# A change to a kernel

A Trainium2 kernel in raw Bass. Each change is traced through the code before it is run; then its result is given, and at the end why.

## The inputs

The reference program's inputs, by name, type and shape:

~~~text
x: float32 [2, 256, 48, 48]
L0_conv_ln_g: float32 [256]
L0_conv_ln_b: float32 [256]
L0_conv_skip_scale: float32 [1]
L0_conv_proj_W: float32 [256, 256]
L0_conv_proj_b: float32 [256]
L0_conv_in_W: float32 [64, 128]
L0_conv_conv_W: float32 [128, 1, 3, 3]
L0_conv_conv_b: float32 [128]
L0_conv_x_proj_W: float32 [4, 36, 128]
L0_conv_dt_W: float32 [4, 128, 4]
L0_conv_dt_b: float32 [4, 128]
L0_conv_A_logs: float32 [512, 16]
L0_conv_Ds: float32 [512]
L0_conv_onorm_g: float32 [128]
L0_conv_onorm_b: float32 [128]
L0_conv_out_W: float32 [128, 64]
L1_ffn_gate_w: float32 [256, 8]
L1_ffn_gate_b: float32 [8]
L1_ffn_W1: float32 [8, 256, 512]
L1_ffn_b1: float32 [8, 512]
L1_ffn_W2: float32 [8, 512, 256]
L1_ffn_b2: float32 [8, 256]
~~~

## The kernel

This version passes the check below. Parts that the changes do not touch are left out, as marked.

~~~python
import math
from contextlib import ExitStack
import concourse.bass as bass
from concourse import mybir
F32 = mybir.dt.float32
BF16 = mybir.dt.bfloat16
F32R = mybir.dt.float32r
U32 = mybir.dt.uint32
I32 = mybir.dt.int32
ALU = mybir.AluOpType
ACT = mybir.ActivationFunctionType
AX = mybir.AxisListType
B, C, H, W = 2, 256, 48, 48
L = H * W
NT = B * L
BR = 4
U = B * BR
DM = C // BR
D = 128
K = 4
R, N = 4, 16
WC = 768
NCH = L // WC
# ... lines 24 to 29 stand in the diff
NB = WC // 128
FLIP, HEAT = 10, 2
TT = 384
NTT = NT // TT
TPI = L // TT
KB = NT // 128
E, HF = 8, 512
HB = HF // 128
TILES = 2 * NT // 128 + E - 1
FAR = 8192
BROWS = 40
ROUND = 12582912.0
class Space:
    def __init__(self, nc, ctx, tag):
        self.nc, self.ctx, self.tag = nc, ctx, tag
    def sb(self, name, shape, dt=F32):
        return self.ctx.enter_context(self.nc.sbuf_tensor(f"{self.tag}_{name}", shape, dt))
    def ps(self, name, shape, dt=F32):
        return self.ctx.enter_context(self.nc.psum_tensor(f"{self.tag}_{name}", shape, dt))
    def sem(self, name):
        return self.nc.alloc_semaphore(f"{self.tag}_{name}")
def products(pe, out, highs, lows, start, stop):
    (wh, xh), (wl, xl) = highs, lows
    pe.matmul(out, wl, xh, start=start, stop=False)
    pe.matmul(out, wh, xl, start=False, stop=False)
    return pe.matmul(out, wh, xh, start=False, stop=stop)
# ... lines 56 to 64 stand in the diff
        a_log = s.sb("a_log", [D, K, N])
        a_exp = s.sb("a_exp", [D, K, N])
# ... lines 67 to 83 stand in the diff
        loads.append((keep["out_W"][:, :], w["out_W"]))
        loads.append((keep["ln_g"][:, :], w["ln_g"].rearrange("(h p) -> p h", h=2)))
        loads.append((keep["ln_b"][:, :], w["ln_b"].rearrange("(h p) -> p h", h=2)))
        loads.append((keep["proj_b"][:, :], w["proj_b"].rearrange("(h p) -> p h", h=2)))
        loads.append((keep["proj_W"][:, :, :], w["proj_W"].rearrange("(h p) n -> p h n", h=2)))
        loads.append((keep["skip"][:, :], w["skip_scale"].partition_broadcast(64)))
        loads.append((a_log[:, :, :], w["A_logs"].rearrange("(k d) n -> d k n", k=K)))
        n_loads = len(loads)
        block = ctx.enter_context(nc.Block())
        @block.sync
# ... lines 94 to 101 stand in the diff
            pool.memset(keep["ones"][:, :], 1.0).then_inc(pool_set, 1)
            pool.memset(keep["eps"][:, :], 1e-5).then_inc(pool_set, 1)
            pool.memset(keep["ln_2_20"][:, :], 20 * math.log(2.0))
            pool.memset(sel_f32[:, :, :], 0.0).then_inc(ones_set, 1)
            pool.wait_ge(ones_set, 2)
            pool.affine_select(out=keep["ident"][:, :], in_=keep["ident"][:, :], compare_op=ALU.not_equal,
                               fill=1.0, base=0, pattern=[[-1, 128]], channel_multiplier=1).then_inc(ident_set, 1)
            for part in range(2):
                pool.wait_ge(ident_set, part + 1)
                v = sel_f32[:, :, :]
                pool.affine_select(out=v, in_=v, compare_op=ALU.not_equal, fill=1.0, base=-N * part,
                                   pattern=[[-1, N], [0, 128]], channel_multiplier=1).then_inc(ident_set, 1)
            pool.wait_ge(ident_set, 3)
            pool.tensor_copy(keep["b_sel"][:, :, :], sel_f32[:, :, :])
# ... lines 116 to 150 stand in the diff
        s = Space(nc, ctx, tag)
        x = s.sb("x", [128, LN, 2, TT])
        xc = s.sb("xc", [128, LN, 2, TT])
        sq = s.sb("sq", [128, LN, 2, TT])
        sd = s.sb("sd", [128, LN, TT])
        rs = s.sb("rs", [128, LN, TT])
        ps_m = s.ps("ps_m", [128, LN, 512])
# ... lines 158 to 166 left out
        def _(sp):
            for ln in range(LN):
                sp.sem_inc(link[ln], 1)
                sp.sem_inc(gone[ln], 16)
            with sp.Fori(0, B) as b:
                with sp.Fori(0, TPI // LN) as i:
                    for ln in range(LN):
                        sp.wait_ge(link[ln], b * (STEP * TPI // LN) + i * STEP + 1)
                        sp.dma_start(x[:, ln, :, :], sv[b, i * LN + ln]).then_inc(came[ln], 16)
                    for ln in range(LN):
                        sp.wait_ge(link[ln], b * (STEP * TPI // LN) + i * STEP + STEP + 1)
# ... lines 178 to 194 left out
        def _(dve):
            with dve.Fori(0, NTT // LN) as i:
                for ln in range(LN):
                    dve.wait_ge(link[ln], i * STEP + 2)
                    mean = ps_m[:, ln, 0:TT].unsqueeze(1).to_broadcast([128, 2, TT])
                    dve.tensor_tensor(xc[:, ln, :, :], x[:, ln, :, :], mean, ALU.subtract).then_inc(link[ln], 1)
                for ln in range(LN):
                    dve.wait_ge(link[ln], i * STEP + 7)
                    inv = rs[:, ln, :].unsqueeze(1).to_broadcast([128, 2, TT])
                    dve.tensor_tensor(xc[:, ln, :, :], xc[:, ln, :, :], inv, ALU.mult).then_inc(link[ln], 1)
        @block.scalar
        def _(act):
            with act.Fori(0, NTT // LN) as i:
# ... lines 208 to 211 left out
                for ln in range(LN):
                    act.wait_ge(link[ln], i * STEP + 5)
                    act.activation(sd[:, ln, :], ps_v[:, ln, 0:TT], ACT.Ln, bias=keep["eps"][:, 0:1]).then_inc(link[ln], 1)
                for ln in range(LN):
                    act.wait_ge(link[ln], i * STEP + 6)
                    act.activation(rs[:, ln, :], sd[:, ln, :], ACT.Exp, scale=-0.5).then_inc(link[ln], 1)
                for ln in range(LN):
                    act.wait_ge(link[ln], i * STEP + 8)
                    for h in range(2):
                        last = act.activation(sq[:, ln, h, :], xc[:, ln, h, :], ACT.Identity,
                                              scale=keep["ln_g"][:, h:h + 1], bias=keep["ln_b"][:, h:h + 1])
                    last.then_inc(link[ln], 1)
def turned(x, at, size):
    return x.rearrange("p (w h) -> p h w", h=H)[:, at // W:(at + size) // W, :]
def like(x, view):
    return x if len(view.shape) == 2 else x.rearrange("p (a b) -> p a b", b=W)
# ... lines 228 to 455 stand in the diff
        ring = lambda name, n, shape=(128, WC), dt=F32: [s.sb(f"{name}{i}", list(shape), dt) for i in range(n)]
        CR, SR, PR, HR, DR, WR = 6, 2, 3, 6, 4, 2
        dd = ring("dd", 2, (128, 2, WC))
        cut = ring("cut", 2, dt=F32R)
        c_rep, b_rep = ring("c_rep", CR), ring("b_rep", SR)
        da, bu = ring("da", DR), ring("bu", SR)
        rows = ring("rows", 2, (N, WC))
        du_t = ring("du_t", 2, (128, WC + NB * N))
        warm = ring("warm", WR, (128, NB, 128))
        h, hc, y = ring("h", N), ring("hc", HR), ring("y", 2)
        ps_p = [s.ps(f"ps_p{i}", [128, 1024]) for i in range(PR)]
        ps_y = s.ps("ps_y", [128, 1024])
# ... lines 468 to 471 left out
        cut_clear, spread_done, ex_done, mult_done, bu_done, scan_done, hc_done, sum_done, y_taken = (
            s.sem(x) for x in ("cut_clear", "spread_done", "ex_done", "mult_done", "bu_done", "scan_done", "hc_done", "sum_done", "y_taken"))
# ... lines 474 to 490 left out
        def _(sp):
            def load_step(u, st, tile0):
# ... lines 493 to 495 left out
                sp.dma_start(dd[st % 2][:, :, :], P["dd"][u, k, cn]).then_inc(dd_here[st % 2], 16)
                sp.dma_start(cut[st % 2][0:2 * N, :].bitcast(F32), P["cut"][u, k, :, :, cn * WC:cn * WC + WC].rearrange("a n l -> (a n) l")).then_inc(dd_here[st % 2], 16)
# ... lines 498 to 508 left out
            def unit(u, first, last):
                for t in range(TILES):
                    st, n = divmod(t, N)
                    k, cn, _, _ = steps[st]
                    at = u * TILES + t
# ... lines 514 to 556 left out
        def _(pe):
# ... lines 558 to 582 left out
            def turn(u, t, first, last):
                slot_free(u, place(t), first, last)
                w = warm_at(t)
                pe.wait_ge(warm_done, u * NW + w + 1)
                for b in range(NB):
                    mm = pe.transpose(ps_p[place(t) % PR][:, b * 128:b * 128 + 128], warm[w % WR][:, b, :], keep["ident"][:, :])
                mm.then_inc(turned_done, 1)
# ... lines 590 to 623 left out
        def _(act):
# ... lines 625 to 634 left out
            def heat(u, t, first):
# ... lines 636 to 640 left out
                for b in range(NB):
                    at = WC + b * N + n
                    last = act.activation(warm[w % WR][:, b, :], du_t[st % 2][:, b * 128:b * 128 + 128], ACT.Identity,
                                          scale=du_t[st % 2][:, at:at + 1])
                last.then_inc(warm_done, 1)
            def unit(u, first, last):
                for t in range(TILES):
# ... lines 648 to 667 left out
                    if n in SOFT:
                        dst = ps_p[place(t) % PR][:, 0:WC]
# ... lines 670 to 676 left out
                    else:
                        dst = da[cool_at(t) % DR][:, :]
# ... lines 679 to 693 left out
        def _(dve):
# ... lines 695 to 701 left out
            def scan(u, t, first):
# ... lines 703 to 718 left out
                at = 0 if back else WC - 1
# ... lines 720 to 737 left out
        def _(pool):
            def drive(u, t, first):
                st, n = divmod(t, N)
                f = soft_at(t)
                pool.wait_ge(dd_here[st % 2], u * (48 * STEP // 2) + 48 * (st // 2) + 48)
                pool.wait_ge(b_here[f % SR], u * (16 * NS // SR) + 16 * (f // SR) + 16)
                if not (first and f < SR):
                    tile = next(x for x in range(-TILES, TILES) if x % N in SOFT and soft_at(x) == f - SR)
                    pool.wait_ge(scan_done, u * TILES + tile + 1 + 3)
                pool.tensor_tensor(bu[f % SR][:, :], dd[st % 2][:, 1, :], b_rep[f % SR][:, :], ALU.mult).then_inc(bu_done, 1)
# ... lines 748 to 770 left out
def merge_phase(nc, P, keep):
    LN = 6
    LAST = 13
    with ExitStack() as ctx:
# ... lines 775 to 777 left out
        xs = s.sb("xs", [128, 2, L])
# ... lines 779 to 817 left out
        def _(dve):
            with dve.Fori(0, U // 2) as i:
                for k in range(2):
                    dve.wait_ge(came[k], i * (16 * (K + 2)) + 16 * (K + 2))
                    for g in range(TL):
                        base = i * (2 * PU) + (k * PU + g * LAST + PU + 1)
                        for ln in range(LN):
                            at = (g * LN + ln) * TT
                            dve.wait_ge(link[ln], base)
                            dve.tensor_tensor(a[ln][:, :], y4[:, k, 0, at:at + TT], y4[:, k, 2, at:at + TT], ALU.add).then_inc(link[ln], 1)
                        for ln in range(LN):
                            at = (g * LN + ln) * TT
                            dve.wait_ge(link[ln], base + 1)
                            dve.scalar_tensor_tensor(yy[ln][:, :], xs[:, k, at:at + TT], keep["d_sum"][:, 0:1],
                                                     a[ln][:, :], ALU.mult, ALU.add).then_inc(link[ln], 1)
# ... lines 833 to 843 left out
                        for ln in range(LN):
                            at = (g * LN + ln) * TT
# ... lines 846 to 864 left out
        def _(act):
            with act.Fori(0, U // 2) as i:
                for k in range(2):
                    for g in range(TL):
# ... lines 869 to 878 left out
                        for ln in range(LN):
                            act.wait_ge(link[ln], base + 10)
                            act.activation(ya[ln][:, :], yy[ln][:, :], ACT.Identity, scale=keep["onorm_g"][:, 0:1],
                                           bias=keep["onorm_b"][:, 0:1]).then_inc(link[ln], 1)
# ... lines 883 to 902 left out
        at = lambda x, i, ln: x[:, :, bass.ds(i * (LN * TT) + ln * TT, TT)]
# ... lines 904 to 1003 left out
        hi_done, lo_done = s.sem("hi_done"), s.sem("lo_done")
# ... lines 1005 to 1072 left out
        ps_b = s.ps("ps_b", [128, LN, 512])
# ... lines 1074 to 1080 left out
        at = lambda x, i, ln: x[:, :, bass.ds(i * (LN * TT) + ln * TT, TT)]
# ... lines 1082 to 1180 left out
def gate_phase(nc, P, w, keep, xl, we):
    with ExitStack() as ctx:
        s = Space(nc, ctx, "gate")
        raw = [s.sb(f"raw{i}", [128, 2 * HF]) for i in range(2)]
        rows = s.sb("rows", [BROWS, HF + C])
        gw = s.sb("gw", [128, 2, E])
        gb = s.sb("gb", [128, E])
        xt = [s.sb(f"xt{i}", [128, 2, C]) for i in range(2)]
        small = lambda name, n=E, dt=F32: s.sb(name, [128, KB, n], dt)
        lg, top, dif = (small(n) for n in ("lg", "top", "dif"))
# ... lines 1191 to 1193 left out
        one = s.sb("one", [128, 2, KB, E])
# ... lines 1195 to 1199 left out
        ident = s.sb("ident", [128, 2, KB])
# ... lines 1201 to 1211 left out
        ps_c = s.ps("ps_c", [128, 2, 512])
        ps_r = s.ps("ps_r", [128, 2, 512])
        ps_i = s.ps("ps_i", [128, 512])
        loaded, gate_full, step_done, ex_done = s.sem("loaded"), s.sem("gate_full"), s.sem("step_done"), s.sem("ex_done")
# ... lines 1216 to 1231 left out
        def _(sp):
# ... lines 1233 to 1239 left out
            def weights(n):
                src, parts, _, _ = srcs[n]
# ... lines 1242 to 1253 left out
        def _(pool):
# ... lines 1255 to 1264 left out
            for n in range(2 * E):
                _, _, hi, lo = srcs[n]
# ... lines 1267 to 1296 left out
        def _(act):
            def cut(n):
                _, parts, hi, _ = srcs[n]
                act.wait_ge(raw_here[n % 2], 16 * (n // 2 + 1))
                act.activation(hi, raw[n % 2][:, :], ACT.Copy).then_inc(hi_cut, 1)
# ... lines 1302 to 1316 left out
        def _(dve):
            dve.wait_ge(rows_cut, 1)
            dve.tensor_tensor(we["rows"][32:32 + E, :], rows[32:32 + E, :], we["rows"][32:32 + E, :].bitcast(F32), ALU.subtract)
# ... lines 1320 to 1344 left out
            for c in range(2):
                at = iota[:, 0:KB]
# ... lines 1347 to 1377 left out
            for c in range(2):
                v = tot[:, :, c, :].rearrange("p e j -> p j e")
                last = dve.tensor_tensor(v, v, ps_r[:, c, 0:KB * E].rearrange("p (j e) -> p j e", e=E), ALU.add)
            last.then_inc(rank_done, 1)
            dve.wait_ge(rank_done, 9)
            for c in range(2):
                v = tot[:, :, c, :].rearrange("p e j -> p j e")
                last = dve.tensor_tensor(one[:, c, :, :], one[:, c, :, :], v, ALU.mult)
# ... lines 1386 to 1422 left out
            dve.tensor_copy(we["to"][:, :], ids[:, :])
def expert_phase(nc, P, keep, acc, we, out):
    with ExitStack() as ctx:
        s = Space(nc, ctx, "moe")
        ring = lambda name, n, shape, dt=F32: [s.sb(f"{name}{i}", shape, dt) for i in range(n)]
# ... lines 1428 to 1444 left out
        ov = out.rearrange("b (h p) y x -> b p h (y x)", h=2)
# ... lines 1446 to 1471 left out
        def _(sp):
# ... lines 1473 to 1476 left out
            def load(t):
                if t >= 2:
                    sp.wait_ge(both_done, BL * (t - 1))
                for c in range(2):
                    at = 1 + FAR * c + t * TT
# ... lines 1482 to 1579 left out
        def _(dve):
# ... lines 1581 to 1590 left out
            for i in range(TILES):
# ... lines 1592 to 1597 left out
                dve.tensor_tensor(v(h_lo[i % 2]), ps_t[i % 2][:, :], v(h_hi[i % 2]).bitcast(F32), ALU.subtract).then_inc(hl_done, 1)
            move_y(TILES - 1)
            def join(t):
                for a in range(BL):
                    dve.wait_ge(first_done, BL * t + a + 1)
                    v = yb[t % 2][:, 0, a, :]
                    dve.scalar_tensor_tensor(v, yb[t % 2][:, 1, a, :], we["v"][:, t * BL + a, 1:2], v, ALU.mult, ALU.add).then_inc(both_done, 1)
            def add(t):
                dve.wait_ge(acc_here, 16 * NTT)
                dve.wait_ge(back_done, t + 1)
                for h in range(2):
                    v = acc[:, h, t * TT:t * TT + TT]
                    last = dve.tensor_tensor(v, v, (ps_x if h == 0 else ps_h)[t % 2][:, 0:TT], ALU.add)
# ... lines 1611 to 1616 left out
def conv_attn_hybrid_kernel(nc, x, w0, w1, out):
    dram = lambda name, shape, dt=F32: nc.dram_tensor(name, shape, dt).ap()
    P = {
# ... lines 1620 to 1625 left out
        "z": dram("z_dram", (B, C, L)),
        "zn": dram("zn_dram", (B, C, L)),
        "x1": dram("x1_dram", (NTT, 128, 2, TT)),
        "x2": dram("x2_dram", (NTT, 128, 2, TT)),
        "xt": dram("xt_dram", (1 + NT, C)),
        "y2": dram("y2_dram", (2 * FAR + 1 + TILES * 128, C)),
    }
    with ExitStack() as ctx:
        s = Space(nc, ctx, "keep")
        shapes = {
            "ident": [128, 128], "ones_c": [128, 128], "ones": [128, 128], "eps": [128, 1], "ln_2_20": [128, 1],
            "ln_g": [128, 2], "ln_b": [128, 2], "proj_b": [128, 2], "proj_W": [128, 2, C],
# ... lines 1638 to 1645 stand in the diff
        with nc.cleanup_on_exit(), ExitStack() as mamba:
# ... lines 1647 to 1652 stand in the diff
            scan_phase(nc, P, keep)
            merge_phase(nc, P, keep)
        norm_phase(nc, "norm1", P["z"], P["zn"], keep)
        o_t = s.sb("o_t", [128, 2, NT])
        with ExitStack() as attn:
            f_hi, f_lo = (attn.enter_context(nc.sbuf_tensor(n, [128, 2, NT], F32R)) for n in ("f_hi", "f_lo"))
# ... lines 1659 to 1664 left out
        we["rows"], we["sel"] = s.sb("rows", [BROWS, HF + C], F32R), s.sb("sel", [BROWS, TILES])
# ... lines 1666 to 1686 left out
~~~

## The check

Each version is built for the chip and then run in the instruction-level simulator with its race detector on. The run must end, and the outputs must be finite and agree with the reference within bounds. A version can fail by a data race, a semaphore race, a deadlock, NaN or inf, wrong values, a read of memory that it has not written, or a refusal by the build. The simulator fills memory that was never written with NaN and refuses most reads of bytes that still belong to an earlier tile.

## Change 1, to the kernel above

~~~diff
--- before.py
+++ after.py
@@ -24,6 +24,8 @@
 HW_ = WC // 2
 STEPS = K * NCH
 PAIRS = 2
+STACK = 104
+PIECE = 512
 SOFT = (4, 12)
 WARM = (1, 3, 6, 8, 10, 13, 15)
 HARD = tuple(n for n in range(N) if n not in SOFT + WARM)
@@ -56,9 +58,8 @@
 def setup_phase(nc, P, w, keep):
     with ExitStack() as ctx:
         s = Space(nc, ctx, "setup")
-        dts_rows = s.sb("dts_rows", [R, K, D])
-        dtw_t = s.sb("dtw_t", [R, K, D])
-        bc_rows = s.sb("bc_rows", [2 * N, K, D])
+        dt_raw = s.sb("dt_raw", [STACK, K, D])
+        x_rows = s.sb("x_rows", [R + 2 * N, K, D])
         conv_taps = s.sb("conv_taps", [128, D, 9])
         in_w2 = s.sb("in_w2", [128, D])
         ds4 = s.sb("ds4", [D, K])
@@ -67,17 +68,19 @@
         sel_f32 = s.sb("sel_f32", [128, N, 128])
         ps_w = s.ps("ps_w", [128, 4, 512])
         loaded, ones_set, ident_set = s.sem("loaded"), s.sem("ones_set"), s.sem("ident_set")
-        weff_ps, bc_ps, exp_done, a_done = s.sem("weff_ps"), s.sem("bc_ps"), s.sem("exp_done"), s.sem("a_done")
-        pool_set, dve_done = s.sem("pool_set"), s.sem("dve_done")
+        bc_ps, exp_done, a_done = s.sem("bc_ps"), s.sem("exp_done"), s.sem("a_done")
+        pool_set, dt_clear, dt_here, dt_cut = s.sem("pool_set"), s.sem("dt_clear"), s.sem("dt_here"), s.sem("dt_cut")
         loads = []
-        loads.append((dts_rows[:, :, :], w["x_proj_W"][:, 0:R, :].rearrange("k c d -> c k d")))
-        loads.append((dtw_t[:, :, :], w["dt_W"].rearrange("k d r -> r k d")))
-        loads.append((bc_rows[:, :, :], w["x_proj_W"][:, R:, :].rearrange("k c d -> c k d")))
+        loads.append((x_rows[:, :, :], w["x_proj_W"].rearrange("k c d -> c k d")))
+        late = [(dt_raw[40:41, :, :], w["dt_b"].rearrange("(a k) d -> a k d", a=1))]
+        for r in range(2):
+            for at in (32, 96):
+                for k in (2 * r, 2 * r + 1):
+                    late.append((dt_raw[at + R * r:at + R * r + R, k, :], w["dt_W"][k].rearrange("d r -> r d")))
         for half in range(2):
             loads.append((in_w2[64 * half:64 * half + 64, :], w["in_W"]))
         loads.append((conv_taps[:, :, :], w["conv_W"].rearrange("d a y x -> (a d) (y x)").partition_broadcast(128)))
         loads.append((ds4[:, :], w["Ds"].rearrange("(k d) -> d k", k=K)))
-        loads.append((keep["dt_b"][:, :], w["dt_b"].rearrange("k d -> d k")))
         loads.append((keep["conv_b"][:, :], w["conv_b"].rearrange("(d a) -> d a", a=1)))
         loads.append((keep["onorm_g"][:, :], w["onorm_g"].rearrange("(d a) -> d a", a=1)))
         loads.append((keep["onorm_b"][:, :], w["onorm_b"].rearrange("(d a) -> d a", a=1)))
@@ -94,8 +97,12 @@
         def _(sp):
             for dst, src in loads:
                 sp.dma_start(dst, src, allow_slow_non_contiguous=True).then_inc(loaded, 16)
+            sp.wait_ge(dt_clear, 1)
+            for dst, src in late:
+                sp.dma_start(dst, src, allow_slow_non_contiguous=True).then_inc(dt_here, 16)
         @block.gpsimd
         def _(pool):
+            pool.memset(dt_raw[:, :, :], 0.0).then_inc(dt_clear, 1)
             pool.memset(keep["ident"][:, :], 0.0).then_inc(ones_set, 1)
             pool.memset(keep["ones_c"][:, :], 1.0 / C).then_inc(pool_set, 1)
             pool.memset(keep["ones_d"][:, :], 1.0 / D).then_inc(pool_set, 1)
@@ -116,35 +123,36 @@
         @block.tensor
         def _(pe):
             pe.wait_ge(loaded, 16 * n_loads)
+            pe.wait_ge(ident_set, 1)
             for k in range(K):
-                mm = pe.matmul(ps_w[:, k, 0:D], dts_rows[:, k, :], dtw_t[:, k, :], start=True, stop=True)
-            mm.then_inc(weff_ps, 1)
-            pe.wait_ge(ident_set, 1)
-            pe.wait_ge(dve_done, 1)
-            for k in range(K):
-                mm = pe.transpose(ps_w[:, k, 256:256 + 2 * N], bc_rows[:, k, :], keep["ident"][0:2 * N, 0:2 * N])
+                mm = pe.transpose(ps_w[:, k, 0:R + 2 * N], x_rows[:, k, :], keep["ident"][0:R + 2 * N, 0:R + 2 * N])
             mm.then_inc(bc_ps, 1)
         @block.scalar
         def _(act):
             act.wait_ge(loaded, 16 * n_loads)
             act.activation(a_exp[:, :, :], a_log[:, :, :], ACT.Exp).then_inc(exp_done, 1)
+            act.wait_ge(dt_here, 16 * len(late))
+            act.activation(keep["w_dt"][:, :, :], dt_raw[:, :, :], ACT.Copy).then_inc(dt_cut, 1)
         @block.vector
         def _(dve):
-            dve.wait_ge(weff_ps, 1)
-            dve.tensor_copy(keep["w_eff"][:, :, :], ps_w[:, :, 0:D]).then_inc(dve_done, 1)
             dve.wait_ge(exp_done, 1)
             dve.wait_ge(pool_set, 4)
+            dve.memset(keep["w_bc"][:, :, :], 0.0)
             dve.tensor_scalar(keep["a_neg"][:, :, :], a_exp[:, :, :], -1.0, None, ALU.mult).then_inc(a_done, 1)
-            for dy in range(3):
+            for dx in range(3):
                 for half in range(2):
                     p = slice(64 * half, 64 * half + 64)
-                    dve.tensor_tensor(keep["w_pair"][p, dy, :], in_w2[p, :], conv_taps[p, :, 3 * dy + half], ALU.mult)
-                dve.tensor_tensor(keep["w_one"][:, dy, :], in_w2[0:64, :], conv_taps[0:64, :, 3 * dy + 2], ALU.mult)
+                    dve.tensor_tensor(keep["w_pair"][p, dx, :], in_w2[p, :], conv_taps[p, :, 3 * half + dx], ALU.mult)
+                dve.tensor_tensor(keep["w_one"][:, dx, :], in_w2[0:64, :], conv_taps[0:64, :, 6 + dx], ALU.mult)
             dve.tensor_reduce(keep["d_sum"][:, :], ds4[:, :], AX.X, ALU.add)
             dve.wait_ge(bc_ps, 1)
-            for r in range(2):
-                dve.tensor_copy(keep["w_bc"][:, :, :].rearrange("d p (b r n) -> d r p b n", b=2, r=2)[:, r],
-                                ps_w[:, 2 * r:2 * r + 2, 256:256 + 2 * N].rearrange("d p (b n) -> d p b n", b=2))
+            for p in range(PAIRS):
+                for k in range(2):
+                    d = p + 2 * k
+                    for to, at, n in ((N * k, R, N), (2 * N + R * k, 0, R), (4 * N + N * k, R + N, N)):
+                        dve.tensor_copy(keep["w_bc"][:, p, to:to + n], ps_w[:, d, at:at + n])
+            dve.wait_ge(dt_cut, 1)
+            dve.tensor_tensor(keep["w_dt_lo"][:, :, :], dt_raw[0:64, :, :], keep["w_dt"][0:64, :, :].bitcast(F32), ALU.subtract)
 def norm_phase(nc, tag, src, dst, keep):
     LN = 6
     with ExitStack() as ctx:
@@ -228,228 +236,275 @@
 def delta_phase(nc, P, keep):
     with ExitStack() as ctx:
         s = Space(nc, ctx, "delta")
-        pad = s.sb("pad", [128, 2, H + 2, W + 2])
-        xs = [s.sb(f"xs{i}", [128, L]) for i in range(2)]
+        img = [s.sb(f"img{i}", [128, L + 2 * W]) for i in range(2)]
+        xs = [s.sb(f"xs{i}", [128, L]) for i in range(3)]
         xt = [s.sb(f"xt{i}", [128, L]) for i in range(2)]
-        ring = lambda name: [s.sb(f"{name}{i}", [128, WC]) for i in range(3)]
-        mag, pos, lg, dm = ring("mag"), ring("pos"), ring("lg"), ring("dm")
-        dd = [s.sb(f"dd{i}", [128, 2, WC]) for i in range(3)]
-        bc = [s.sb(f"bc{i}", [4 * N, L]) for i in range(2)]
-        b_hi = [s.sb(f"b_hi{i}", [2 * N, L], F32R) for i in range(2)]
-        b_lo = [s.sb(f"b_lo{i}", [2 * N, L], F32R) for i in range(2)]
-        ps_a = [s.ps(f"ps_a{i}", [128, 2, 512]) for i in range(3)]
-        ps_b = s.ps("ps_b", [4 * N, 512])
-        ps_c = s.ps("ps_c", [128, 512])
-        cleared, x_done, xt_done = s.sem("cleared"), s.sem("x_done"), s.sem("xt_done")
-        img_here = [s.sem("img_here0"), s.sem("img_here1")]
-        xs_out = [s.sem("xs_out0"), s.sem("xs_out1")]
-        a_full, b_full, b_taken, c_full, c_taken = (s.sem(x) for x in ("a_full", "b_full", "b_taken", "c_full", "c_taken"))
-        mag_done, ex_done, lg_done, hi_done = (s.sem(x) for x in ("mag_done", "ex_done", "lg_done", "hi_done"))
-        dm_done, co_done, sm_done, delta_done = (s.sem(x) for x in ("dm_done", "co_done", "sm_done", "delta_done"))
-        du_done, lo_done = s.sem("du_done"), s.sem("lo_done")
-        dd_out = [s.sem(f"dd_out{i}") for i in range(3)]
+        bc = [s.sb(f"bc{i}", [6 * N, L]) for i in range(2)]
+        cut = [s.sb(f"cut{i}", [STACK, L], F32R) for i in range(2)]
+        mag = [s.sb(f"mag{i}", [128, PIECE]) for i in range(3)]
+        de = [s.sb(f"de{i}", [128, 2 * L]) for i in range(2)]
+        du = [s.sb(f"du{i}", [128, 2 * L]) for i in range(2)]
+        ps_a = [s.ps(f"ps_a{i}", [128, PIECE]) for i in range(3)]
+        ps_e = [s.ps(f"ps_e{i}", [128, PIECE]) for i in range(3)]
+        ps_b = s.ps("ps_b", [128, PIECE])
+        ps_c = s.ps("ps_c", [128, PIECE])
+        cleared, ones_set, xs_ready, xt_ready = s.sem("cleared"), s.sem("ones_set"), s.sem("xs_ready"), s.sem("xt_ready")
+        img_here = [s.sem(f"img_here{i}") for i in range(2)]
+        xs_out = [s.sem(f"xs_out{i}") for i in range(3)]
         bc_out = [s.sem(f"bc_out{i}") for i in range(2)]
+        dd_out = [s.sem(f"dd_out{i}") for i in range(2)]
+        a_full, b_full, c_full, c_taken = (s.sem(x) for x in ("a_full", "b_full", "c_full", "c_taken"))
+        even_taken, odd_taken, hi_done, lo_done = (s.sem(x) for x in ("even_taken", "odd_taken", "hi_done", "lo_done"))
+        mag_done, ex_done, dm_done, co_done, v_done = (s.sem(x) for x in ("mag_done", "ex_done", "dm_done", "co_done", "v_done"))
+        ln_done, de_done, du_done = (s.sem(x) for x in ("ln_done", "de_done", "du_done"))
         block = ctx.enter_context(nc.Block())
-        UP = U // 2
-        Q = STEPS
+        G = U * PAIRS
+        IG = 2 * L // PIECE
+        CG = 2 * NCH
+        LOGS = 3
+        SLOTS = (0, 1, 3, 4, 6, 7)
         src = P["xn"].rearrange("b (r c) l -> (b r) c l", r=BR)
-        halves = lambda x: x[:, :].rearrange("p (a b) -> p a b", a=2)
-        order = [(p + 2 * r, c) for p in range(PAIRS) for r in range(2) for c in range(NCH)]
         bcd = P["bc"].rearrange("u (r p) b n l -> u p b r n l", p=PAIRS)
         cutd = P["cut"].rearrange("u (r p) a n l -> u p a r n l", p=PAIRS)
+        def spans(i):
+            lo, hi = i * PIECE, i * PIECE + PIECE
+            if hi <= L or lo >= L:
+                return [(lo // L, lo % L, 0, PIECE)]
+            return [(0, lo, 0, L - lo), (1, 0, L - lo, PIECE)]
+        def blocks_for(i):
+            return min(TPI, -(-min(L, i * PIECE + PIECE) // TT))
+        def conv_block(g, i):
+            u, p = divmod(g, PAIRS)
+            unit = u + 1 if p == 0 else u + 2
+            return (unit, (3 if p == 0 else 0) + i // 3) if unit < U else None
+        def proj_block(g, i):
+            return (g + 1, SLOTS.index(i)) if i in SLOTS and g + 1 < G else None
         @block.sync
         def _(sp):
-            def load_image(n, k):
-                img = src[n].rearrange("c (h w) -> c h w", h=H)
-                for half in range(2):
-                    sp.dma_start(pad[64 * half:64 * half + 64, k, 1:H + 1, 1 - half:W + 1 - half], img).then_inc(img_here[k], 16)
-            def keep_bc(u, unit, p):
-                sp.wait_ge(b_taken, unit * Q + 6 * p + 6 + 1)
+            def load_image(u):
+                if u >= 2:
+                    sp.wait_ge(c_full, TPI * (u - 2) + TPI)
+                sp.dma_start(img[u % 2][0:64, W:W + L], src[u]).then_inc(img_here[u % 2], 16)
+                sp.dma_start(img[u % 2][64:128, 0:L], src[u]).then_inc(img_here[u % 2], 16)
+            def store_xs(u):
+                sp.wait_ge(xs_ready, u + 1)
+                sp.dma_start(P["xs"][u], xs[u % 3][:, :]).then_inc(xs_out[u % 3], 16)
+            def store_bc(g):
+                u, p = divmod(g, PAIRS)
+                sp.wait_ge(even_taken, 3 * g + 3)
+                sp.wait_ge(lo_done, TPI * g + TPI)
                 for b in range(2):
-                    sp.dma_start(bcd[u, p, b], bc[p][32 * b:32 * b + 32, :]).then_inc(bc_out[p], 16)
-                sp.wait_ge(lo_done, unit * PAIRS + p + 1)
-                for a, cut in enumerate((b_hi, b_lo)):
-                    sp.dma_start(cutd[u, p, a], cut[p][:, :].bitcast(F32)).then_inc(bc_out[p], 16)
-            def pair(i, last):
-                for k in range(2):
-                    unit = i * 2 + k
-                    sp.wait_ge(x_done, unit + 1)
-                    sp.dma_start(P["xs"][i * 2 + k], xs[k][:, :]).then_inc(xs_out[k], 16)
-                    if not last:
-                        load_image(i * 2 + (k + 2), k)
-                    for q, (d, c) in enumerate(order):
-                        t = k * Q + q
-                        sp.wait_ge(du_done, unit * Q + q + 2)
-                        sp.dma_start(P["dd"][i * 2 + k, d, c], dd[t % 3][:, :, :]).then_inc(dd_out[t % 3], 16)
-                        if q == 8:
-                            keep_bc(i * 2 + k, unit, 0)
-                    keep_bc(i * 2 + k, unit, 1)
+                    sp.dma_start(bcd[u, p, b], bc[g % 2][64 * b:64 * b + 32, :]).then_inc(bc_out[g % 2], 16)
+                for a in range(2):
+                    sp.dma_start(cutd[u, p, a], cut[g % 2][64 * a:64 * a + 32, :].bitcast(F32)).then_inc(bc_out[g % 2], 16)
+            def store_dd(g):
+                u, p = divmod(g, PAIRS)
+                for j in range(CG):
+                    r, c = divmod(j, NCH)
+                    sp.wait_ge(du_done, CG * g + j + 1)
+                    for k, x in enumerate((de, du)):
+                        sp.dma_start(P["dd"][u, p + 2 * r, c, :, k, :], x[g % 2][:, j * WC:j * WC + WC]).then_inc(dd_out[g % 2], 16)
             sp.wait_ge(cleared, 1)
+            load_image(0)
+            load_image(1)
+            store_xs(0)
+            load_image(2)
+            store_bc(0)
+            for g in range(G):
+                u, p = divmod(g, PAIRS)
+                if g:
+                    store_dd(g - 1)
+                if g + 1 < G:
+                    store_bc(g + 1)
+                if p == 0 and u + 1 < U:
+                    store_xs(u + 1)
+                    if u + 3 < U:
+                        load_image(u + 3)
+            store_dd(G - 1)
             for k in range(2):
-                load_image(k, k)
-            with sp.Fori(0, UP - 1) as i:
-                pair(i, False)
-            pair(UP - 1, True)
+                sp.wait_ge(dd_out[k], 32 * CG * (G // 2))
+                sp.wait_ge(bc_out[k], 64 * (G // 2))
             for k in range(3):
-                sp.wait_ge(dd_out[k], 16 * (U * Q // 3) + 16)
-            for k in range(2):
-                sp.wait_ge(bc_out[k], 64 * U + 64)
-                sp.wait_ge(xs_out[k], 16 * UP + 16)
+                sp.wait_ge(xs_out[k], 16 * ((U + 2 - k) // 3))
         @block.tensor
         def _(pe):
-            def convolve(unit, k, t):
+            def convolve(unit, t, first, last):
                 o = ps_c[:, 0:TT]
+                ov = o.rearrange("p (r w) -> p r w", w=W)
+                iv = img[unit % 2][:, :].rearrange("p (r w) -> p r w", w=W)
                 r0 = t * (TT // W)
-                pe.wait_ge(c_taken, unit * TPI + t + 1)
-                for dy in range(3):
-                    rows = slice(r0 + dy, r0 + dy + TT // W)
-                    pe.matmul(o, keep["w_pair"][:, dy, :], pad[:, k, rows, 0:W], start=dy == 0, stop=False)
-                    mm = pe.matmul(o, keep["w_one"][:, dy, :], pad[0:64, k, rows, 2:W + 2], start=False, stop=dy == 2)
-                mm.then_inc(c_full, 1)
-            def pair(i, last):
-                for k in range(2):
-                    unit = i * 2 + k
-                    pe.wait_ge(x_done, unit + 1)
-                    for q, (d, c) in enumerate(order):
-                        x = xs[k] if q < 6 else xt[k]
-                        if q == 6:
-                            pe.wait_ge(xt_done, unit + 1)
-                        pe.wait_ge(delta_done, unit * Q + q + 1)
-                        for h in range(2):
-                            at = c * WC + h * HW_
-                            mm = pe.matmul(ps_a[(k * Q + q) % 3][:, h, 0:HW_], keep["w_eff"][:, d, :], x[:, at:at + HW_], start=True, stop=True)
-                        mm.then_inc(a_full, 1)
-                        pe.wait_ge(b_taken, unit * Q + q + 1)
-                        at = (q % 6) * HW_
-                        pe.matmul(ps_b[:, 0:HW_], keep["w_bc"][:, q // 6, :], x[:, at:at + HW_], start=True, stop=True).then_inc(b_full, 1)
-                        if q % 2 == 1 and not (last and k):
-                            if q == 1:
-                                pe.wait_ge(img_here[(k + 1) % 2], i * 32 + 32 * k + 32)
-                            convolve(unit + 1, (k + 1) % 2, q // 2)
-            pe.wait_ge(img_here[0], 32)
+                RB = TT // W
+                if first == 0:
+                    if t == 0:
+                        pe.wait_ge(img_here[unit % 2], 32 * (unit // 2) + 32)
+                    pe.wait_ge(c_taken, unit * TPI + t)
+                taps = [(dx, one) for dx in (1, 0, 2) for one in range(2)]
+                for n in range(first, last):
+                    dx, one = taps[n]
+                    a, b = max(0, 1 - dx), min(W, W + 1 - dx)
+                    if one:
+                        lhs, rows, x = keep["w_one"][:, dx, :], slice(r0 + 2, r0 + 2 + RB), iv[0:64]
+                    else:
+                        lhs, rows, x = keep["w_pair"][:, dx, :], slice(r0, r0 + RB), iv
+                    mm = pe.matmul(ov[:, :, a:b], lhs, x[:, rows, a + dx - 1:b + dx - 1], start=n == 0, stop=n == 5)
+                if last == 6:
+                    mm.then_inc(c_full, 1)
+            def project(g, b):
+                u, p = divmod(g, PAIRS)
+                m = TPI * g + b
+                if b == 0:
+                    if p == 0:
+                        pe.wait_ge(xs_ready, u + 1)
+                    else:
+                        pe.wait_ge(xt_ready, u + 1)
+                if m:
+                    pe.wait_ge(lo_done, m)
+                    pe.wait_ge(even_taken, (m + 1) // 2)
+                x = xs[u % 3] if p == 0 else xt[u % 2]
+                pe.matmul(ps_b[0:6 * N, 0:TT], keep["w_bc"][:, p, :], x[:, b * TT:b * TT + TT], start=True, stop=True).then_inc(b_full, 1)
+            def expand(g, i):
+                n = g * IG + i
+                pe.wait_ge(hi_done, TPI * g + blocks_for(i))
+                pe.wait_ge(lo_done, TPI * g + blocks_for(i))
+                if n >= 3:
+                    pe.wait_ge(v_done, n - 2)
+                for r, at, a, b in spans(i):
+                    d = g % PAIRS + 2 * r
+                    pe.matmul(ps_a[n % 3][:, a:b], keep["w_dt"][:, d, :], cut[g % 2][:, at:at + b - a], start=True, stop=False)
+                    mm = pe.matmul(ps_a[n % 3][:, a:b], keep["w_dt_lo"][:, d, :], cut[g % 2][0:64, at:at + b - a], start=False, stop=True)
+                mm.then_inc(a_full, 1)
             for t in range(TPI):
-                convolve(0, 0, t)
-            with pe.Fori(0, UP - 1) as i:
-                pair(i, False)
-            pair(UP - 1, True)
+                convolve(0, t, 0, 6)
+            for t in range(3):
+                convolve(1, t, 0, 6)
+            pe.wait_ge(ones_set, 2)
+            for b in range(TPI):
+                project(0, b)
+            for g in range(G):
+                for i in range(IG):
+                    expand(g, i)
+                    if proj_block(g, i):
+                        project(*proj_block(g, i))
+                    if conv_block(g, i) and i % 3:
+                        convolve(*conv_block(g, i), 3 * (i % 3) - 3, 3 * (i % 3))
         @block.scalar
         def _(act):
-            def silu(unit, k):
-                act.wait_ge(c_taken, unit * TPI + TPI + 1)
-                act.activation(xs[k][:, :], xs[k][:, :], ACT.Silu, bias=keep["conv_b"][:, 0:1]).then_inc(x_done, 1)
-            def log(unit, k, q):
-                j = (k * Q + q) % 3
-                act.wait_ge(dm_done, unit * Q + q + 1)
-                act.activation(lg[j][:, :], dm[j][:, :], ACT.Ln, bias=1.0).then_inc(lg_done, 1)
-            def cut(unit, p):
-                act.wait_ge(b_taken, unit * Q + 6 * p + 6 + 1)
-                act.wait_ge(bc_out[p], unit * 64 + 64)
-                act.activation(b_hi[p][:, :], bc[p][0:2 * N, :], ACT.Copy).then_inc(hi_done, 1)
-            def pair(i, last):
-                for k in range(2):
-                    unit = i * 2 + k
-                    for q, (d, c) in enumerate(order):
-                        j = (k * Q + q) % 3
-                        act.wait_ge(a_full, unit * Q + q + 1)
-                        act.activation(halves(mag[j]), ps_a[j][:, :, 0:HW_], ACT.Abs, bias=keep["dt_b"][:, d:d + 1]).then_inc(mag_done, 1)
-                        act.activation(halves(pos[j]), ps_a[j][:, :, 0:HW_], ACT.Relu, bias=keep["dt_b"][:, d:d + 1]).then_inc(mag_done, 1)
-                        act.wait_ge(mag_done, unit * (2 * Q) + 2 * q + 2)
-                        act.activation(ps_a[j][:, :, 0:HW_], halves(mag[j]), ACT.Exp, scale=-1.0).then_inc(ex_done, 1)
-                        if q % 3 == 2:
-                            for r in range(q - 2, q + 1):
-                                log(unit, k, r)
-                        if q == 8:
-                            cut(unit, 0)
-                    cut(unit, 1)
-                    if not (last and k):
-                        silu(unit + 1, (k + 1) % 2)
-            for k in range(2):
-                act.sem_inc(xs_out[k], 16)
-                act.sem_inc(bc_out[k], 64)
-            for k in range(3):
-                act.sem_inc(dd_out[k], 16)
-            silu(0, 0)
-            with act.Fori(0, UP - 1) as i:
-                pair(i, False)
-            pair(UP - 1, True)
+            def silu(u):
+                act.wait_ge(c_taken, TPI * u + TPI)
+                act.activation(xs[u % 3][:, :], xs[u % 3][:, :], ACT.Silu, bias=keep["conv_b"][:, 0:1]).then_inc(xs_ready, 1)
+            def take_block(g, b):
+                m = TPI * g + b
+                act.wait_ge(b_full, m + 1)
+                if b == 0 and g >= 2:
+                    act.wait_ge(bc_out[g % 2], 64 * (g // 2))
+                    act.wait_ge(a_full, IG * (g - 1))
+                if m % 2 == 0:
+                    act.activation(bc[g % 2][:, b * TT:b * TT + TT], ps_b[0:6 * N, 0:TT], ACT.Copy).then_inc(even_taken, 1)
+                act.activation(cut[g % 2][0:40, b * TT:b * TT + TT], ps_b[0:40, 0:TT], ACT.Copy).then_inc(hi_done, 1)
+            def magnitude(n):
+                act.wait_ge(a_full, n + 1)
+                act.activation(mag[n % 3][:, :], ps_a[n % 3][:, :], ACT.Abs).then_inc(mag_done, 1)
+            def log(g, r):
+                act.wait_ge(co_done, IG * g + 3 * r + 3)
+                x = du[g % 2][:, r * 3 * PIECE:(r + 1) * 3 * PIECE]
+                act.activation(x, x, ACT.Ln, bias=1.0).then_inc(ln_done, 1)
+            silu(0)
+            act.wait_ge(ones_set, 2)
+            for b in range(TPI):
+                take_block(0, b)
+            magnitude(0)
+            for g in range(G):
+                for i in range(IG):
+                    n = g * IG + i
+                    if n + 1 < G * IG:
+                        magnitude(n + 1)
+                    act.wait_ge(mag_done, n + 1)
+                    if n >= 3:
+                        act.wait_ge(co_done, n - 2)
+                    act.activation(ps_e[n % 3][:, :], mag[n % 3][:, :], ACT.Exp, scale=-1.0).then_inc(ex_done, 1)
+                    if i + 1 < IG and proj_block(g, i + 1):
+                        take_block(*proj_block(g, i + 1))
+                    if i == IG - 1 and g + 1 < G and proj_block(g + 1, 0):
+                        take_block(*proj_block(g + 1, 0))
+                for r in range(LOGS):
+                    log(g, r)
+                if g % PAIRS == 0 and g // PAIRS + 1 < U:
+                    silu(g // PAIRS + 1)
         @block.vector
         def _(dve):
-            def take_conv(unit, k, t):
+            def take_conv(unit, t):
+                if t == 0 and unit >= 3:
+                    dve.wait_ge(xs_out[unit % 3], 16 * (unit // 3))
+                    dve.wait_ge(du_done, CG * (PAIRS * (unit - 3) + 1))
+                    dve.wait_ge(xt_ready, unit - 2)
                 dve.wait_ge(c_full, unit * TPI + t + 1)
-                dve.tensor_copy(xs[k][:, t * TT:t * TT + TT], ps_c[:, 0:TT]).then_inc(c_taken, 1)
-            def correct(unit, k, q):
-                j = (k * Q + q) % 3
-                dve.wait_ge(dm_done, unit * Q + q + 1)
-                x = ps_a[j][:, :, 0:HW_]
-                dve.tensor_tensor(x, x, halves(dm[j]), ALU.subtract).then_inc(co_done, 1)
-            def add_log(unit, k, q):
-                j = (k * Q + q) % 3
-                dve.wait_ge(lg_done, unit * Q + q + 1)
-                dve.wait_ge(co_done, unit * Q + q + 1)
-                x = ps_a[j][:, :, 0:HW_]
-                dve.tensor_tensor(x, x, halves(lg[j]), ALU.add).then_inc(sm_done, 1)
-            def end(i, unit, k, q):
-                j = (k * Q + q) % 3
-                dve.wait_ge(sm_done, unit * Q + q + 1)
-                dve.wait_ge(dd_out[j], i * (16 * 2 * Q // 3) + 16 * ((k * Q + q) // 3) + 16)
-                dve.tensor_tensor(halves(dd[j][:, 0, :]), ps_a[j][:, :, 0:HW_], halves(pos[j]), ALU.add).then_inc(delta_done, 1)
-            def pair(i, last):
-                for k in range(2):
-                    unit = i * 2 + k
-                    def take_bc(q):
-                        p, at = q // 6, (q % 6) * HW_
-                        dve.wait_ge(b_full, unit * Q + q + 1)
-                        if q % 6 == 0:
-                            dve.wait_ge(bc_out[p], unit * 64 + 64)
-                        dve.tensor_copy(bc[p][:, at:at + HW_], ps_b[:, 0:HW_]).then_inc(b_taken, 1)
-                    for q in range(Q):
-                        j = (k * Q + q) % 3
-                        dve.wait_ge(ex_done, unit * Q + q + 1)
-                        dve.tensor_scalar(halves(dm[j]), ps_a[j][:, :, 0:HW_], 1.0, -1.0, ALU.add, ALU.add).then_inc(dm_done, 1)
-                        take_bc(q)
-                        if q % 2 == 1 and not (last and k):
-                            if q == 1:
-                                n = (k + 1) % 2
-                                dve.wait_ge(xs_out[n], i * 16 + 16 * k + 16)
-                                dve.wait_ge(du_done, unit * Q + 1)
-                            take_conv(unit + 1, (k + 1) % 2, q // 2)
-                        correct(unit, k, q)
-                        if q % 3 == 2:
-                            for r in range(q - 2, q + 1):
-                                add_log(unit, k, r)
-                                if r > q - 2:
-                                    end(i, unit, k, r - 1)
-                            end(i, unit, k, q)
-            dve.memset(pad[:, :, :, :], 0.0).then_inc(cleared, 1)
-            dve.sem_inc(delta_done, 3)
-            dve.sem_inc(du_done, 1)
-            dve.sem_inc(b_taken, 1)
-            dve.sem_inc(c_taken, 1)
+                dve.tensor_copy(xs[unit % 3][:, t * TT:t * TT + TT], ps_c[:, 0:TT]).then_inc(c_taken, 1)
+            def take_block(g, b):
+                m = TPI * g + b
+                dve.wait_ge(hi_done, m + 1)
+                if m % 2:
+                    dve.tensor_copy(bc[g % 2][:, b * TT:b * TT + TT], ps_b[0:6 * N, 0:TT]).then_inc(odd_taken, 1)
+                at = slice(b * TT, b * TT + TT)
+                dve.tensor_tensor(cut[g % 2][64:STACK, at], ps_b[0:40, 0:TT], cut[g % 2][0:40, at].bitcast(F32), ALU.subtract).then_inc(lo_done, 1)
+            for k in range(2):
+                dve.memset(img[k][:, :], 0.0)
+            for k in range(2):
+                last = dve.memset(cut[k][32:64, :].bitcast(F32), 1.0)
+                last.then_inc(ones_set, 1)
+            last = dve.memset(mag[0][:, 0:1], 0.0)
+            last.then_inc(cleared, 1)
             for t in range(TPI):
-                take_conv(0, 0, t)
-            with dve.Fori(0, UP - 1) as i:
-                pair(i, False)
-            pair(UP - 1, True)
+                take_conv(0, t)
+            for t in range(3):
+                take_conv(1, t)
+            for b in range(TPI):
+                take_block(0, b)
+            for g in range(G):
+                for i in range(IG):
+                    n = g * IG + i
+                    at = slice(i * PIECE, i * PIECE + PIECE)
+                    if i == 0 and g >= 2:
+                        dve.wait_ge(dd_out[g % 2], 32 * CG * (g // 2))
+                    dve.wait_ge(ex_done, n + 1)
+                    dve.tensor_scalar(du[g % 2][:, at], ps_e[n % 3][:, :], 1.0, -1.0, ALU.add, ALU.add).then_inc(dm_done, 1)
+                    if i + 1 < IG and proj_block(g, i + 1):
+                        take_block(*proj_block(g, i + 1))
+                    if i == IG - 1 and g + 1 < G and proj_block(g + 1, 0):
+                        take_block(*proj_block(g + 1, 0))
+                    dve.wait_ge(dm_done, n + 1)
+                    dve.tensor_tensor(de[g % 2][:, at], ps_e[n % 3][:, :], du[g % 2][:, at], ALU.subtract).then_inc(co_done, 1)
+                    if conv_block(g, i) and i % 3 == 2:
+                        take_conv(*conv_block(g, i))
+                    dve.wait_ge(co_done, n + 1)
+                    dve.scalar_tensor_tensor(de[g % 2][:, at], ps_a[n % 3][:, :], 0.0, de[g % 2][:, at], ALU.max, ALU.add).then_inc(v_done, 1)
         @block.gpsimd
         def _(pool):
-            def lower(unit, p):
-                pool.wait_ge(hi_done, unit * PAIRS + p + 1)
-                pool.tensor_tensor(b_lo[p][:, :], bc[p][0:2 * N, :], b_hi[p][:, :].bitcast(F32), ALU.subtract).then_inc(lo_done, 1)
-            with pool.Fori(0, UP) as i:
-                for k in range(2):
-                    unit = i * 2 + k
-                    pool.wait_ge(x_done, unit + 1)
-                    for q, (d, c) in enumerate(order):
-                        t = k * Q + q
-                        x = xs[k] if q < 6 else xt[k]
-                        pool.wait_ge(delta_done, unit * Q + q + 1 + 3)
-                        pool.tensor_tensor(dd[t % 3][:, 1, :], dd[t % 3][:, 0, :], x[:, c * WC:c * WC + WC], ALU.mult).then_inc(du_done, 1)
-                        if q == 0:
-                            pool.tensor_copy(xt[k][:, :].rearrange("p (w h) -> p w h", h=H),
-                                             xs[k][:, :].rearrange("p (h w) -> p w h", h=H)).then_inc(xt_done, 1)
-                        if q == 8:
-                            lower(unit, 0)
-                    lower(unit, 1)
+            def turn(u):
+                pool.wait_ge(xs_ready, u + 1)
+                if u >= 2:
+                    pool.wait_ge(b_full, TPI * (PAIRS * (u - 2) + 2))
+                pool.tensor_copy(xt[u % 2][:, :].rearrange("p (w h) -> p w h", h=H),
+                                 xs[u % 3][:, :].rearrange("p (h w) -> p w h", h=H)).then_inc(xt_ready, 1)
+            def add_log(g, j):
+                at = slice(j * WC, j * WC + WC)
+                pool.wait_ge(ln_done, LOGS * g + j // 2 + 1)
+                pool.wait_ge(v_done, IG * g + (j * WC + WC - 1) // PIECE + 1)
+                pool.tensor_tensor(de[g % 2][:, at], de[g % 2][:, at], du[g % 2][:, at], ALU.add).then_inc(de_done, 1)
+            def drive(g, j):
+                u, p = divmod(g, PAIRS)
+                at, c = slice(j * WC, j * WC + WC), j % NCH
+                x = xs[u % 3] if p == 0 else xt[u % 2]
+                pool.wait_ge(de_done, CG * g + j + 1)
+                pool.tensor_tensor(du[g % 2][:, at], de[g % 2][:, at], x[:, c * WC:c * WC + WC], ALU.mult).then_inc(du_done, 1)
+            turn(0)
+            for g in range(G):
+                for j in range(CG + 1):
+                    if j < CG:
+                        add_log(g, j)
+                    if j:
+                        drive(g, j - 1)
+                if g % PAIRS == 0 and g // PAIRS + 1 < U:
+                    turn(g // PAIRS + 1)
 def scan_phase(nc, P, keep):
     with ExitStack() as ctx:
         s = Space(nc, ctx, "scan")
@@ -1638,8 +1693,8 @@
         }
         scan_shapes = {
             "ones_d": [128, 128], "a_neg": [D, K, N],
-            "w_eff": [128, K, D], "w_bc": [128, PAIRS, 4 * N], "w_pair": [128, 3, D], "w_one": [DM, 3, D],
-            "dt_b": [D, K], "conv_b": [D, 1], "onorm_g": [D, 1], "onorm_b": [D, 1], "out_W": [D, DM], "d_sum": [D, 1],
+            "w_bc": [128, PAIRS, 6 * N], "w_pair": [128, 3, D], "w_one": [DM, 3, D],
+            "conv_b": [D, 1], "onorm_g": [D, 1], "onorm_b": [D, 1], "out_W": [D, DM], "d_sum": [D, 1],
             "skip": [DM, 1],
         }
         keep = {name: s.sb(name, shape) for name, shape in shapes.items()}
@@ -1647,6 +1702,8 @@
             m = Space(nc, mamba, "layer0")
             keep |= {name: m.sb(name, shape) for name, shape in scan_shapes.items()}
             keep["b_sel"] = m.sb("b_sel", [128, N, 128], F32R)
+            keep["w_dt"] = m.sb("w_dt", [STACK, K, D], F32R)
+            keep["w_dt_lo"] = m.sb("w_dt_lo", [64, K, D], F32R)
             setup_phase(nc, P, w0, keep)
             norm_phase(nc, "norm0", x.rearrange("b c y x -> b c (y x)"), P["xn"], keep)
             delta_phase(nc, P, keep)
~~~

### Trace

1. Hunks in order.
   - Constants `STACK = 104`, `PIECE = 512`.
   - setup_phase allocations: `dt_raw`, `x_rows` replace three row buffers; semaphores `dt_clear`, `dt_here`, `dt_cut` replace `weff_ps`, `dve_done`.
   - setup loads: `late` list of nine DMAs into `dt_raw`.
   - setup SP/Pool: memset of `dt_raw`, then the late DMAs.
   - setup PE/ACT/DVE: one transpose of 36 rows into `ps_w`, `w_dt`, `w_dt_lo`, a 96-column `w_bc`, re-indexed conv taps.
   - delta_phase: rewritten, with rings `img`, `xs`, `xt`, `bc`, `cut`, `mag`, `de`, `du`; eight PSUM tensors; unrolled loops over G groups.
   - kernel: `w_bc`, `w_dt`, `w_dt_lo` shapes; `w_eff` and `dt_b` gone.

2. Constants: U = 8, G = 16, IG = 4608/512 = 9, TPI = 6, CG = 6, SLOTS = (0, 1, 3, 4, 6, 7). PSUM in delta: `ps_a` 3, `ps_e` 3, `ps_b` 1, `ps_c` 1, which is 8 banks of 2 KiB, exactly the eight that exist.

3. SBUF in delta, bytes per partition: img 19200, xs 27648, xt 18432, bc 18432, cut 18432, mag 6144, de 36864, du 36864, sum 182016. The kept tensors add about 3616 and 17172. The total is about 202804 against about 212,800, so roughly 10 KB is left.

4. Setup: are all rows of `dt_raw` written before ACT reads them? `pool.memset(dt_raw...)` increments `dt_clear`; SP waits for it; ACT waits `dt_here` for 16 * 9. Rows 32:40, 40 and 96:104 are filled and the rest stay zero. The removed `dve_done` guarded `ps_w` between two PE uses, and only one PE use remains, so the guard has no subject now.

5. `dve.memset(keep["w_bc"])` is followed by `tensor_copy` into the same bytes on the same queue with no wait between them on that memset's own completion. Is this a write-after-write hazard? About eleven DVE instructions and `dve.wait_ge(bc_ps, 1)` stand between. The Trainium skill describes the Vector engine as strict FIFO, with a drain that is not a visibility fence for a following read; it does not say that two writes can land reversed. This stays a small residual risk.

6. Layout of `cut`: w_bc columns 0:32 are B, 32:40 dt, 64:96 C. ACT writes rows 0:40, DVE writes rows 64:104, and the memset of rows 32:64 to 1.0 leaves row 40 to carry `dt_b`. ACT waits `ones_set` 2 before overwriting rows 32:40. All 104 rows are written before `expand` reads them. The lo rows 96:104 meet the second copy of dt_W. The arithmetic agrees.

7. Convolution: `img` has 50 rows; the lower half holds image row r at r+1, the upper half at r. `w_pair` with rows r0 gives dy 0 and 1, `w_one` with r0+2 gives dy 2; for t = 5 the last row is 49. The first tap, dx = 1, covers all 48 columns with start, so the narrower taps accumulate on written columns. `img` reuse closes with `sp.wait_ge(c_full, TPI * (u - 2) + TPI)`.

8. `ps_b` handover: `project` for m > 0 waits `lo_done` at m and `even_taken` at (m+1)//2. Block m-1 is read by ACT, then by DVE after `hi_done`, so no two engines touch that bank together. This requires every block m to be taken by both ACT and DVE. Is each one taken?

9. PE order: blocks (0, 0..5), m = 0..5, come before the group loop. Then at g = 0, i = 0, `expand(0, 0)` runs, and `proj_block(0, 0)`: 0 is in SLOTS and 1 < 16, so it returns (1, 0). PE runs `project(1, 0)`, m = 6: it needs `xt_ready` 1, `lo_done` 6 and `even_taken` 3, all reached. `b_full` becomes 7. At i = 1, PE runs `expand(0, 1)`, then `project(1, 1)`, m = 7, which waits `lo_done` 7 and `even_taken` 4.

10. ACT order: `take_block(0, b)` for b = 0..5, then `magnitude(0)`, then the loop. At i = 0 it issues `magnitude(1)`, the Exp, and the test `proj_block(g, i + 1)` = `proj_block(0, 1)` = (1, 1). So it calls `take_block(1, 1)`, m = 7, which waits `b_full` at 8. The slot-0 case is covered only by `if i == IG - 1 and g + 1 < G and proj_block(g + 1, 0)`, which at g = 0 gives (2, 0). No line gives (1, 0).

11. DVE order: `take_block(0, b)` for six blocks leaves `lo_done` at 6. At g = 0, i = 0 it waits `ex_done` 1, writes `du`, then calls `take_block(1, 1)`, which waits `hi_done` at 8. `hi_done` stands at 6. Again no `take_block(1, 0)` appears before the loop, so DVE does not supply the missing block either.

12. Could another increment fill in? `lo_done` is incremented only in DVE `take_block`, `even_taken` only in ACT `take_block` for even m, `b_full` only in `project`. PE waits for `lo_done` 7, ACT for `b_full` 8 (it is 7), DVE for `hi_done` 8 (it is 6). Each waits on the next with nobody ahead: a closed cycle.

13. Does PE reach that point? `expand(0, 0)` needs `hi_done` and `lo_done` 2 (blocks_for(0) = 2), and `expand(0, 1)` needs 3; both are at 6. `a_full` 2 lets `magnitude(1)` run. So the stop comes just after the second expand, on any timing.

14. Remaining places, briefly. `cut` and `bc` reuse waits `bc_out` 64 * (g//2) and `a_full` IG * (g-1), matching four DMAs per group and nine expands. `xs` reuse waits `xs_out`, `du_done` and `xt_ready`. These counts agree but are not reached.

15. Ranking: the uncollected block (1, 0) is certain on every schedule and stops PE, ACT and DVE in the first group of delta_phase. The `w_bc` memset order in setup is earlier but only possible. The forecast is a deadlock.

Verdict before the run: it deadlocks (chance of passing: 3 in 100).

### Result

The version failed with a data race.

~~~text
RaceCondition: Single-core race (core 0)
WRITE(layer0_w_bc) without proper synchronization with prior op WRITE(layer0_w_bc) which is DVE instruction #1, but this WRITE is only synchronized with DVE instructions through #0.
Prior Instruction I-119 : DVE Memset wait:S[setup_pool_set]>=4 out=[dt.float32@layer0_w_bc_set:[[192, 128], [1, 192]]] mode=Const constant=0 
Current Instruction I-132 : DVE TensorCopy wait:S[setup_bc_ps]>=1 out=[dt.float32@layer0_w_bc_set:[[192, 128], [1, 16]]] in=[dt.float32@setup_ps_w_set+4:[[2048, 128], [1, 16]]] 
~~~

## Trying a fix

Step 5 found it: I-119, DVE #1, memsets all `w_bc`; I-132's copy rewrites 16 columns, ordered only through #0. The following `a_neg` instruction increments `a_done`, which covers #1, so waiting there suffices. Steps 9 to 12's uncollected block (1, 0) also needs both takers.

~~~diff
--- before.py
+++ after.py
@@ -147,4 +147,5 @@
             dve.tensor_reduce(keep["d_sum"][:, :], ds4[:, :], AX.X, ALU.add)
             dve.wait_ge(bc_ps, 1)
+            dve.wait_ge(a_done, 1)
             for p in range(PAIRS):
                 for k in range(2):
@@ -414,4 +415,5 @@
                 take_block(0, b)
             magnitude(0)
+            take_block(1, 0)
             for g in range(G):
                 for i in range(IG):
@@ -460,4 +462,5 @@
             for b in range(TPI):
                 take_block(0, b)
+            take_block(1, 0)
             for g in range(G):
                 for i in range(IG):
~~~

The wait on `a_done` orders every `w_bc` copy after the memset. Before the loops, ACT and DVE now collect (1, 0): `b_full` reaches 7, `hi_done` and `lo_done` follow, and `even_taken` becomes 4, which `project(1, 1)` needs. `magnitude(0)` stays first because `expand(0, 0)` precedes that projection. No buffer grows. The remaining risk is a fault in the rewritten delta phase, which has not run; its later reuse counts agree when recounted. Chance of passing: 77 in 100.

The patched version deadlocked.

~~~text
DeadlockException: Deadlock detected!
simulate(): machine quiescent with 17 timeline(s) still parked — deadlock:
  core 0 I-1051: parked on SemWait { wait: SyncWait { sync_type: semaphore, id: 130, ant_name: Some("delta_xs_ready"), wait_mode: sem_ge_imm, wait_value: Some(2), wait_reg: None }, receive_overhead_ns: 12 }
  core 0 I-2354: parked on SemWait { wait: SyncWait { sync_type: semaphore, id: 142, ant_name: Some("delta_b_full"), wait_mode: sem_ge_imm, wait_value: Some(13), wait_reg: None }, receive_overhead_ns: 4 }
  core 0 I-3483: parked on SemWait { wait: SyncWait { sync_type: semaphore, id: 147, ant_name: Some("delta_hi_done"), wait_mode: sem_ge_imm, wait_value: Some(13), wait_reg: None }, receive_overhead_ns: 7 }
  core 0 I-3485: parked on DeviceAcquire { device: Engine { engine: DVE, component: WAIT_STAGE }, role: OTHER, parts: DeviceParts { mask: 65535, mode: 0 } }
[cut]
~~~

### A second try, on top of the first

The `w_bc` race is gone and the simulation passed block (1, 0); a second deadlock, missed by the first recount, now shows. ACT waits for `b_full` 13 and DVE for `hi_done` 13: both want block m = 12, which is (2, 0). PE projects it at g = 1, i = 0, and must first see `xs_ready` 2. That value comes only from `silu(1)`. ACT calls it after the take of (2, 0) at g = 0, i = 8. It also needs `c_taken` 12, whose last increment DVE gives after its own take. So change 1's next-group take stands too early on both engines. It must follow `take_conv` on DVE and `silu` on ACT. Which instruction I-1051 is, the message leaves open, and its list is cut.

~~~diff
--- before.py
+++ after.py
@@ -427,10 +427,10 @@
                     if i + 1 < IG and proj_block(g, i + 1):
                         take_block(*proj_block(g, i + 1))
-                    if i == IG - 1 and g + 1 < G and proj_block(g + 1, 0):
-                        take_block(*proj_block(g + 1, 0))
                 for r in range(LOGS):
                     log(g, r)
                 if g % PAIRS == 0 and g // PAIRS + 1 < U:
                     silu(g // PAIRS + 1)
+                if g + 1 < G and proj_block(g + 1, 0):
+                    take_block(*proj_block(g + 1, 0))
         @block.vector
         def _(dve):
@@ -473,10 +473,10 @@
                     if i + 1 < IG and proj_block(g, i + 1):
                         take_block(*proj_block(g, i + 1))
-                    if i == IG - 1 and g + 1 < G and proj_block(g + 1, 0):
-                        take_block(*proj_block(g + 1, 0))
                     dve.wait_ge(dm_done, n + 1)
                     dve.tensor_tensor(de[g % 2][:, at], ps_e[n % 3][:, :], du[g % 2][:, at], ALU.subtract).then_inc(co_done, 1)
                     if conv_block(g, i) and i % 3 == 2:
                         take_conv(*conv_block(g, i))
+                    if i == IG - 1 and g + 1 < G and proj_block(g + 1, 0):
+                        take_block(*proj_block(g + 1, 0))
                     dve.wait_ge(co_done, n + 1)
                     dve.scalar_tensor_tensor(de[g % 2][:, at], ps_a[n % 3][:, :], 0.0, de[g % 2][:, at], ALU.max, ALU.add).then_inc(v_done, 1)
~~~

At the end of group 0, DVE finishes the correction and the convolution copy, so `co_done` 9 and `c_taken` 12 release the logs and `silu(1)`. `xs_ready` 2 then lets PE project (2, 0). `expand(1, 0)`, ahead of it, needs only `v_done` 7, already reached. Odd groups depend on `xt_ready`, supplied by `turn(0)` for group 1 and by a turn after an earlier Pool group for the others. Counts and storage do not change. Later ring reuse and the numbers remain unrun, which keeps some risk. Chance of passing: 80 in 100.

The patched version passed the check.

The run confirms the three mends together, but not on a chip. The wait on `a_done` and the early take of (1, 0) cure their faults. In odd groups, which call no `silu`, the moved take on ACT also stands after the logs, which the cycle did not require. Clearing only `w_bc` columns 40:64 would also have kept the two writes apart (not run). "needs only `v_done` 7" is false: `expand(1, 0)` also waits for `hi_done` and `lo_done` 8, already reached.

## Why change 1 failed

The race message gives the first rule, as this race detector holds it: program order on the Vector engine does not order two writes to the same bytes, and a wait or an explicit drain must cover the first. `bc_ps` follows PE, which waits only on `loaded` and `ident_set`, so it covers no DVE write. Before the change `w_bc` had no memset, so its copies had no earlier write to follow.

The second rule comes from the deadlock: an engine that serves its instructions in order must not wait for a block before it issues work that the block's producer needs. Before the change DVE issued `take_conv` for a unit's last convolution block ahead of every `take_bc` of that unit.

A chip would likely be unharmed by the race (not run). The Trainium skill calls the queue strict FIFO (PSUM page) and measures one intervening DVE op as enough for a read after write (VectorE page). Eleven stand here; for write after write this is an inference.

The trace in hindsight. Step 5 reached the exact pair and then let it go as "a small residual risk", because "About eleven DVE instructions and `dve.wait_ge(bc_ps, 1)` stand between". It weighed FIFO order on the chip, whereas the race detector asks for a wait that covers the first write. Tracing `bc_ps` back to PE, and noting that nothing on DVE waits for `a_done`, the first increment after the memset, would have shown that none does. Step 15 then ranked this fault as "only possible", although setup_phase runs first and the missing order is the same on every schedule.

The deadlock of steps 9 to 13 recounts correctly, but it was not run alone, since the race came first. Step 10 met the take that gives (2, 0) and asked only which block it names. Asking what PE needs before projecting that block would have led to `xs_ready` and to the cycle that the first try met. The patched version closes both.

To carry over. When a change makes the Vector engine write the same bytes twice, as with a clear ahead of partial writes, follow the waits between them and check that one covers the first write's completion, by its own increment or, as with `a_done`, by that of a later compute instruction on that engine, or that an explicit drain stands between them. Under this race detector, queue order between two such writes on the Vector engine and unrelated instructions in between do not count. When work is taken ahead of its group, check also that every block has its takers, and that each engine issues, ahead of its wait for a block, all that the block's producer needs from it.
